# A change to a kernel

A Trainium2 kernel in raw Bass. Each change is traced through the code before it is run; then its result is given, and at the end why.

## The inputs

The reference program's inputs, by name, type and shape:

~~~text
x: float32 [512, 768]
src: int32 [8704]
dst: int32 [8704]
edge_type_3: int32 [8704]
edge_type_4: int32 [8704]
L0_gnn_W1: float32 [768, 6144]
L0_gnn_a_src1: float32 [8, 768]
L0_gnn_a_dst1: float32 [8, 768]
L0_gnn_b1: float32 [6144]
L0_gnn_W2: float32 [6144, 768]
L0_gnn_a_src2: float32 [1, 768]
L0_gnn_a_dst2: float32 [1, 768]
L0_gnn_b2: float32 [768]
L1_gnn_W1: float32 [3, 768, 768]
L1_gnn_q1: float32 [768, 4]
L1_gnn_k1: float32 [768, 4]
L1_gnn_b1: float32 [768]
L1_gnn_W2: float32 [3, 768, 768]
L1_gnn_q2: float32 [768, 1]
L1_gnn_k2: float32 [768, 1]
L1_gnn_b2: float32 [768]
L2_gnn_W1: float32 [4, 768, 768]
L2_gnn_root1: float32 [768, 768]
L2_gnn_b1: float32 [768]
L2_gnn_W2: float32 [4, 768, 768]
L2_gnn_root2: float32 [768, 768]
L2_gnn_b2: float32 [768]
L2_gnn_W3: float32 [4, 768, 768]
L2_gnn_root3: float32 [768, 768]
L2_gnn_b3: float32 [768]
L3_gnn_W1: float32 [768, 768]
L3_gnn_b1: float32 [768]
L3_gnn_W2: float32 [768, 768]
L3_gnn_b2: float32 [768]
~~~

## The kernel

This version passes the check below. Parts that the changes do not touch are left out, as marked.

~~~python
from contextlib import ExitStack
import concourse.bass as bass
import numpy as np
from concourse import mybir
F32 = mybir.dt.float32
F32R = mybir.dt.float32r
BF16 = mybir.dt.bfloat16
F16 = mybir.dt.float16
I16 = mybir.dt.int16
I32 = mybir.dt.int32
ALU = mybir.AluOpType
ACT = mybir.ActivationFunctionType
P = 128
N = 512
D = 768
E = 8704
NB = N // P
KB = D // P
HW = D // 2
# ... lines 20 to 23 left out
CH = E // P
NEG = -1.0e30
EPS_SOFTMAX = 1e-16
# ... lines 27 to 37 left out
def early_loads(nc, ctx):
    early = ctx.enter_context(nc.sbuf_tensor("early", [P, NB * D + 8 * HW], F32))
# ... lines 40 to 48 left out
def split_early(early):
    acc = early[:, 0:NB * D].rearrange("p (m f) -> p m f", m=NB)
    w_raw = early[:, NB * D:NB * D + 6 * HW].rearrange("p (t a f) -> p t a f", t=3, a=2)
    hv = early[:, NB * D + 6 * HW:NB * D + 8 * HW].rearrange("p (a f) -> p a f", a=2)
# ... lines 53 to 63 left out
def count_and_weigh(nc, shared, x, weights, attn1, bias_rows, counts, masks, flag):
    edges, wkq, hidden_bias = shared["edges"], shared["wkq"], shared["hidden_bias"]
    with ExitStack() as ctx:
        def sb(name, shape, dt):
            return ctx.enter_context(nc.sbuf_tensor(name, shape, dt))
# ... lines 69 to 73 left out
        first = sb("first", [P, CH], F32)
# ... lines 75 to 82 left out
        whole = sb("whole", [P, 2, NB, N], F32)
# ... lines 84 to 96 left out
        late = src_hot[:, 8 * NB:].rearrange("p c n -> p (c n)").bitcast(F32)
# ... lines 98 to 102 left out
        ps = ctx.enter_context(nc.psum_tensor("count_ps", [P, 2, NB, N], F32))
# ... lines 104 to 152 left out
        def _(sp):
# ... lines 154 to 164 left out
            for done, (slot, half) in enumerate(order):
                if done == 5:
                    acc, w_raw, _ = split_early(early)
# ... lines 168 to 188 left out
        def _(pool):
# ... lines 190 to 195 left out
            for group in range(last):
                pair, g = divmod(group, per_pair)
                slot = group % 2
# ... lines 199 to 224 left out
            def copy(dst, src, bias=0.0, scale=1.0):
                return nc.scalar.activation(dst, src, ACT.Copy, bias=bias, scale=scale)
# ... lines 227 to 279 left out
        def _(dve):
# ... lines 281 to 324 left out
            slot = last % 2
# ... lines 326 to 364 left out
        def _(pe):
            for group, (begin, end) in enumerate(spans):
                bank = group % 2
# ... lines 368 to 445 left out
SUM_BANK = (0, 1, 2, 3, 6, 7)
# ... lines 447 to 455 stand in the diff
def tile_at(h, s):
# ... lines 457 to 465 left out
def graph_layers(nc, shared, x, weights, attn0, attn1, attn2, bias_cols, bias_rows, counts, masks, flag, kept, out):
# ... lines 467 to 469 left out
    with ExitStack() as ctx:
        def sb(name, shape, dt):
            return ctx.enter_context(nc.sbuf_tensor(name, shape, dt))
# ... lines 473 to 476 left out
        cols_x = sb("cols_x", [P, 2, KB, N], F32R)
# ... lines 478 to 483 left out
        prob = sb("prob", [P, 2, NB, N], F32R)
        w_pair = sb("w_pair", [P, 2, 2, KB, HW], F32R)
        early, raw_in, res_in = shared["early"]
        stored, last_stored = shared["stores"]
        acc, w_raw, hv = split_early(early)
        multi = sb("multi", [P, NB * D], F32)
        mask = sb("edge_mask", [P, NB, N], BF16)
        xt = sb("xt", [P, 2, N], F32)
# ... lines 492 to 497 stand in the diff
        sel = sb("sel", [P, 3 * 8], F32R)
# ... lines 499 to 501 left out
        al = sb("al", [P, 2, 2, NB], F32)
# ... lines 503 to 505 left out
        ks1 = sb("ks1", [P, 2, REL3, HEADS1, NB], F32)
# ... lines 507 to 520 left out
        rows = [wide[i][:].rearrange("p a (m f) -> p a m f", m=NB) for i in range(3)]
# ... lines 522 to 526 left out
        prob_sets = [prob, cols_x]
        count16 = [multi[:, 1024 * r:1024 * (r + 1)].bitcast(I16).rearrange("p (m n) -> p m n", m=NB) for r in range(3)]
        vec = multi[:, 1024:1024 + 2 * D].rearrange("p (a f) -> p a f", a=2)
        vec4 = multi[:].rearrange("p (a f) -> p a f", a=NB)
        resid = multi[:].rearrange("p (m f) -> p m f", m=NB)
        scale_bc = multi[:, 1024:].rearrange("p (r n) -> p r n", r=REL4)
# ... lines 533 to 539 left out
        y_ring = [yt[:, 0], yt[:, 1], hv.rearrange("p a n -> p (a n)")[:, 0:N]]
# ... lines 541 to 552 left out
        ps = ctx.enter_context(nc.psum_tensor("ps", [P, 8, N], F32))
        consts = sem("consts")
        w_high = sem("w_high")
        w_low = sem("w_low")
        prod_done = sem("prod_done")
        tile_copied = sem("tile_copied")
        rows_ready = sem("rows_ready")
# ... lines 560 to 570 left out
        rd_done = sem("rd_done")
# ... lines 572 to 592 left out
        wt_copied = sem("late_copied")
# ... lines 594 to 610 left out
        scale_ready = sem("scale_ready")
# ... lines 612 to 616 left out
        deg_read = sem("deg_read")
# ... lines 618 to 636 left out
        def _(sp):
            def load_pass(j):
                for p in range(3):
                    sp.wait_ge(w_low, j * 3 + (p - 2))
                    sp.dma_start(w_raw[:, p], weights[bass.ds(j, 1), p]).then_inc(raw_in[p], 16)
# ... lines 642 to 648 left out
            sp.dma_start(vec, attn0[0:1].partition_broadcast(P)).then_inc(vec_in, 16)
# ... lines 650 to 671 left out
        def _(pool):
            def low_of(dst, whole, high):
                return nc.gpsimd.tensor_tensor(dst, whole, high.bitcast(F32), ALU.subtract)
# ... lines 675 to 682 stand in the diff
            nc.gpsimd.memset(sel_f, 0.0).then_inc(sel_done, 1)
            for i, first in enumerate((0, 24, 64, 88)):
                pool.wait_ge(sel_done, i + 1)
                nc.gpsimd.affine_select(out=sel_f, in_=sel_f, compare_op=ALU.not_equal, fill=1.0, base=-first,
                                        pattern=[[-1, 24]], channel_multiplier=1).then_inc(sel_done, 1)
            def probability_low(t):
                r, s = t // NB, t % NB
                pool.wait_ge(x_hi, 140 + t + 1)
                low_of(prob_sets[r % 2][:, 1, s, :], y_ring[t % 3], prob_sets[r % 2][:, 0, s, :]).then_inc(x_lo, 1)
            def relation_low(first_tile, first_pass, ahead=None):
                for r in range(REL3):
                    for u in range(8):
# ... lines 695 to 698 left out
                        pool.wait_ge(tile_copied, first_tile + 8 * r + u + 1)
                        low_of(rows[r][:, 1, m, part], hv[:, m % 2], rows[r][:, 0, m, part]).then_inc(rows_low, 1)
# ... lines 701 to 708 left out
            for i, (h, s, c) in enumerate(items):
# ... lines 710 to 714 left out
                if c is None:
                    low_of(prob[:, 1, s % 4, :], y_ring1[i % 3], prob[:, 0, s % 4, :]).then_inc(x_lo, 1)
                    if (h, s) == (HEADS1 - 1, REL3 * NB - 1):
                        weights_low(1, 3 * 39)
                        pool.wait_ge(w_low, 3 * 40)
                else:
                    f, part = PIECES[2 * h + c]
                    low_of(cols_x[part, 1, f, :], y_ring1[i % 3][part], cols_x[part, 0, f, :]).then_inc(x_lo, 1)
# ... lines 723 to 728 left out
            for i in range(8):
                m, part = i // 2, slice(i % 2 * HW, (i % 2 + 1) * HW)
                pool.wait_ge(acc_scaled, i + 1)
                nc.gpsimd.tensor_tensor(acc[:, m, part], acc[:, m, part], resid1[:, m, part], ALU.add).then_inc(resid_added, 1)
# ... lines 733 to 736 left out
        def _(pe):
            def product(j, m, left, free, value, turned=None, ready=None):
                if free is not None:
                    pe.wait_ge(free, value)
                for k in range(KB):
                    if turned is not None and m == 0:
                        pe.wait_ge(turn_lo, turned + k + 1)
                    if ready is not None:
                        pe.wait_ge(ready[0], ready[1] + k + 1)
                    if m == 0 and k % 2 == 0:
                        pe.wait_ge(w_low, j * 3 + (k // 2 + 1))
                    for a, b in ((0, 0), (0, 1), (1, 0)):
                        mm = nc.tensor.matmul(ps[:, m, 0:HW], left[:, a, k, m * P:(m + 1) * P], w_pair[:, slot_of[0], b, k, :],
                                              start=(k == 0 and a + b == 0), stop=(k == KB - 1 and a == 1))
                mm.then_inc(prod_done, 1)
# ... lines 752 to 762 left out
            def spread_uv():
                nc.tensor.matmul(ps[:, 7, :], pick[:, 0:1].to_broadcast([4, P]), q_rows, start=True, stop=True)
                nc.tensor.matmul(ps[:, 6, :], pick[:, 1:2].to_broadcast([4, P]), q_rows, start=True, stop=True).then_inc(misc_done, 1)
# ... lines 766 to 788 left out
            def weigh_weights(g, base=0):
                pe.wait_ge(wt_copied, base + g + 1)
                for unit in range(2 * g, 2 * g + 2):
# ... lines 792 to 797 left out
                                          start=(n == 0 and ft == 0), stop=end)
                    if end and t == 2:
                        mm.then_inc(wk_done, 1)
            def late_weights():
                pe.wait_ge(tile_copied, 16)
                for g in range(WT_GROUPS + 1):
                    if g < WT_GROUPS:
                        turn_weights(g)
                    if g >= 1:
                        weigh_weights(g - 1)
            def turn_late_weights():
                pe.wait_ge(wk_lo, 1)
                for k in range(KB):
                    for a in range(2):
                        column = 8 * (2 * k + a)
                        mm = nc.tensor.matmul(ps[:, 3, column:column + 8], wk_row[:, a, k * P:(k + 1) * P], sel[0:8, 0:8],
                                              start=True, stop=True)
                mm.then_inc(wk_turned, 1)
            def head(h, parity, j_rows, j_out, with_next, with_last):
                if with_next:
                    for u in range(8):
                        n, m = u // 4, u % 4
                        slot_of[0] = n
# ... lines 821 to 829 stand in the diff
                                pe.wait_ge(rd_done, h)
                            turn_source()
                        elif u == (1 if with_last else 2):
                            pe.wait_ge(q_ready, h * 2 + 1)
                            if with_last:
                                pe.wait_ge(x_pre, h * 10)
                            spread_source()
                        elif u == 6:
# ... lines 838 to 854 left out
                pe.wait_ge(rows_ready, h * 8 + 8)
# ... lines 856 to 863 left out
            def out_product(x_head, j, before, small_of=None):
                if before is tile_copied:
                    pe.wait_ge(x_lo, x_head * 10 + 10)
                for u in range(8):
# ... lines 868 to 874 left out
                    if small_of is not None:
                        h = small_of
                        if u == 0:
                            pe.wait_ge(kc_ready, h + 1)
                            pe.wait_ge(rd_done, h)
# ... lines 880 to 883 left out
                        elif u == 3:
# ... lines 885 to 888 left out
            for u in range(8):
                slot_of[0] = u // 4
# ... lines 891 to 897 stand in the diff
            for i in range(3):
# ... lines 899 to 932 left out
            def turn_last_weights():
                pe.wait_ge(wk_hi, 2)
# ... lines 935 to 943 stand in the diff
                        for a in range(2):
                            mm = nc.tensor.matmul(ps[:, 5, 2 * m:2 * m + 2], weights_of[:, a, s, m * P:(m + 1) * P], ones[:, 0:2],
                                                  start=(s + m + a == 0), stop=(s + a == NB), skip_group_check=True)
# ... lines 947 to 952 stand in the diff
                        if s == NB - 1:
                            mm.then_inc(row_done, 1)
                    if s in small:
                        small[s]()
                for m in range(NB):
                    pe.wait_ge(row_read, units + m + 1)
                    for s in range(NB):
                        for a, b in ((0, 0), (0, 1), (1, 0)):
                            mm = nc.tensor.matmul(ps[:, m, 0:HW], weights_of[:, a, s, m * P:(m + 1) * P],
# ... lines 962 to 970 stand in the diff
                        for a in range(2):
                            mm = nc.tensor.matmul(ps[:, 5, 2 * m:2 * m + 2], weights_of[:, a, s, m * P:(m + 1) * P], ones[:, 0:2],
# ... lines 973 to 987 stand in the diff
                        for a, b in ((0, 0), (0, 1), (1, 0)):
                            mm = nc.tensor.matmul(ps[:, banks[i], 0:HW], weights_of[:, a, s, m * P:(m + 1) * P],
                                                  source[:, b, s, n * HW:(n + 1) * HW],
                                                  start=(s + a + b == 0), stop=(s == NB - 1 and a == 1))
                    mm.then_inc(row_done, 1)
            def attention_tile(i):
                if i < 2:
                    pe.wait_ge(acc_added, 69 + FIRST_BANK[i])
                elif i == 4:
                    pe.wait_ge(wk_hi, 2)
# ... lines 998 to 1004 stand in the diff
                    pe.wait_ge(kc_ready, kc_count)
# ... lines 1006 to 1073 left out
            pe.wait_ge(tile_copied, 86)
            rounds = REL3 * HEADS1
            for g in range(rounds):
                h, r = g // REL3, g % REL3
                if r == 0 and h >= 2:
                    pe.wait_ge(agg_read, 48 + 2 * (h - 1))
                    pe.wait_ge(rd_done, 8 + h - 1)
                chunk0 = (0, 1, 3, 4)[h]
                if h == 0:
                    pe.wait_ge(rows_low, 8 * (r + 1))
# ... lines 1084 to 1090 stand in the diff
                    pe.wait_ge(x_lo, tile_at(h, r * NB + s) + 1)
                    begin, end = r == 0 and s == 0, r == REL3 - 1 and s == NB - 1
                    for a in range(2):
                        nc.tensor.matmul(ps[:, 4 + h % 2, :], ones[:], prob[:, a, s, :], start=(begin and a == 0), stop=(end and a == 1))
                    for c in range(2):
                        f = chunk0 + c
                        for a, b in ((0, 0), (0, 1), (1, 0)):
                            mm = nc.tensor.matmul(ps[:, 2 * (h % 2) + c, :], rows[r][:, a, s, f * P:(f + 1) * P], prob[:, b, s, :],
                                                  start=(begin and a + b == 0), stop=(end and a == 1))
                    mm.then_inc(p_used, 1)
            def first_product(j, tiles, chunks):
                for m in tiles:
                    for k in chunks:
                        if m == 0 and k % 2 == 0:
                            pe.wait_ge(w_low, j * 3 + (k // 2 + 1))
# ... lines 1106 to 1118 left out
            for r in range(REL3):
                for u in range(8):
                    n, m = u // 4, u % 4
                    slot_of[0] = n
                    if r or n:
                        pe.wait_ge(rows_ready, 64 + 8 * r + 4 * n - 4 + m + 1)
# ... lines 1125 to 1140 left out
            def last_source():
                pe.wait_ge(vb_ready, 23)
                max_round(12, 35, 0)
            def spread_last_source():
# ... lines 1145 to 1147 left out
                turn_small(uvc_of[2], 4)
            def spread_last_uv():
# ... lines 1150 to 1157 stand in the diff
            pe.wait_ge(den_read, 3)
            pe.wait_ge(rows_low, 48)
            def third_tile(i):
                if 3 <= i < 7:
# ... lines 1162 to 1168 stand in the diff
                    mm = nc.tensor.transpose(ps[:, SUM_BANK[count % KB], m * P:(m + 1) * P], cols[:, count % KB, m * P:(m + 1) * P], ident[:])
                mm.then_inc(back_done, 1)
            pe.wait_ge(small_in, 32)
            many = pe.value_load(flag_sb[0:1, 0:1], min_val=0, max_val=1)
            def edge_sums(number, cnt, back=None, scaled=cols_done, first_back=0):
                pe.wait_ge(cnt_lo, cnt)
                for f in range(KB):
# ... lines 1176 to 1178 left out
                    if number < REL4 and f == 1:
                        pe.wait_ge(deg_read, number + 1)
# ... lines 1181 to 1184 left out
                    bank = ps[:, 4 + f % 2, :]
# ... lines 1186 to 1196 left out
            def source_sums(number, cnt, split, banks):
# ... lines 1198 to 1205 left out
                for f in range(KB):
                    bank = ps[:, banks[f], :]
# ... lines 1208 to 1286 left out
            pe.wait_ge(scale_ready, REL4)
# ... lines 1288 to 1298 left out
        def _(act):
            def copy(dst, src):
                return nc.scalar.activation(dst, src, ACT.Copy)
            def split_high(j, slot, wait=True):
                for p in range(3):
                    act.wait_ge(raw_in[p], j * 16 + 16)
# ... lines 1305 to 1317 stand in the diff
                copy(q_rows[0:width, :], ps[0:width, bank, :]).then_inc(q_ready, 1)
            def copy_v(count):
# ... lines 1320 to 1328 left out
            def exponential(w, slot, bias):
                act.wait_ge(x_pre, w + 1)
                nc.scalar.activation(xt[:, slot], xt[:, slot], ACT.Exp, bias=bias).then_inc(x_exp, 1)
# ... lines 1332 to 1335 left out
            def high(w, y, dst, part=slice(0, P)):
                act.wait_ge(x_mid, w + 1)
                copy(dst, y[part]).then_inc(x_hi, 1)
            def turn(count):
                for f in range(KB):
                    act.wait_ge(turn_done, count + f + 1)
                    copy(cols_x[:, 0, f, :], ps[:, 4 + f % 4, :]).then_inc(turn_hi, 1)
# ... lines 1343 to 1345 left out
            def copy_weights(first, end, base=0):
                for g in range(first, end):
                    act.wait_ge(wt_turned, base + g + 1)
                    copy(wt_cols[g % 2], ps[:, 4 + g % 2, :]).then_inc(wt_copied, 1)
            def head(h, parity, j_rows, j_out, with_next, with_last):
# ... lines 1351 to 1357 stand in the diff
                            if not with_last:
                                split_high(j_rows + 1, 1)
                        elif u == 3:
                            split_high(j_rows + 2, 0)
                        if u == 6:
                            copy_rows(h * 5 + 3, 4)
                        elif u == 7:
# ... lines 1365 to 1369 left out
                    act.wait_ge(rows_ready, h * 8 + 16)
                    act.dma_start(vec, attn0[bass.ds(h + 2, 1)].partition_broadcast(P)).then_inc(vec_in, 16)
# ... lines 1372 to 1386 left out
                else:
# ... lines 1388 to 1391 left out
                    late = ps[:, 3, 0:16 * KB].rearrange("p (k a v) -> p k a v", k=KB, a=2)
                    for a in range(2):
                        copy(wkq[:, :, a, 8 * HEAD_R:8 * (HEAD_R + 1)], late[:, :, a, :]).then_inc(wkq_ready, 1)
                for f in range(KB + 1):
                    if f < KB:
                        elu_exponential(h * 10 + (4 + f), f % 2, y_tiles[f % 3], b_cols[:, bass.ds(h * KB + f, 1)])
# ... lines 1398 to 1404 stand in the diff
            act.dma_start(vec, attn0[1:2].partition_broadcast(P)).then_inc(vec_in, 16)
# ... lines 1406 to 1415 left out
            for m in range(NB):
                act.wait_ge(acc_added, 64 + NB + m + 1)
                copy(rows[0][:, 0, m, :], acc[:, m, :]).then_inc(rows_top, 1)
# ... lines 1419 to 1503 left out
            def exponentials(r, first=0, end=NB + 1):
                for s in range(first, end):
                    if s < NB:
                        exponential(140 + 4 * r + s, s % 2, ks1[:, 1, r, 0, s:s + 1])
                    if s >= 1:
                        high(140 + 4 * r + s - 1, y_ring[(4 * r + s - 1) % 3], prob_sets[r % 2][:, 0, s - 1, :])
# ... lines 1510 to 1512 left out
            for r in range(REL3):
                for u in range(8):
# ... lines 1515 to 1522 stand in the diff
                    if r and u == 7:
# ... lines 1524 to 1527 left out
                    elif r == 2 and u == 5:
# ... lines 1529 to 1535 stand in the diff
            act.wait_ge(prod_done, 4 * 44)
            exponentials(1)
# ... lines 1538 to 1549 left out
            def count_high(number):
# ... lines 1551 to 1555 left out
                copy(prob[:, 0], cnt16).then_inc(cnt_hi, 1)
# ... lines 1557 to 1563 left out
            def source_high(m):
                act.wait_ge(acc_ready, NB + m + 1)
                copy(rows[0][:, 0, m, :], acc[:, m, :]).then_inc(rows_high, 1)
# ... lines 1567 to 1575 left out
            def edge_high(number, dst):
                for f in range(KB):
                    t = number * KB + f
                    act.wait_ge(y_done, t + 1)
                    copy(dst[:, 0, f, :], xt[:, f % 2]).then_inc(y_hi, 1)
            def rows_back(count):
                f = count % KB
                act.wait_ge(back_done, count + 1)
                copy(rows[0][:, 0, :, f * P:(f + 1) * P], ps[:, SUM_BANK[f], :].rearrange("p (m n) -> p m n", m=NB)).then_inc(back_hi, 1)
            def finish_columns(i, j, next_weights, keep_columns):
                for f in range(KB + 1):
                    if f < KB:
                        act.wait_ge(prod_done, 4 * j + (f + 1 + (f + 1) // 3))
                        bias = hidden_bias[:, i, f:f + 1]
                        if keep_columns:
                            nc.scalar.activation(cols_x[:, 0, f, :], ps[:, SUM_BANK[f], :], ACT.Relu, bias=bias).then_inc(turn_hi, 1)
# ... lines 1592 to 1626 left out
            for m in range(NB):
                block_root(2, m)
                act.wait_ge(acc_ready, 2 * NB + m + 1)
                nc.scalar.activation(rows[0][:, 0, m, :], acc[:, m, :], ACT.Copy, scale=zc[:, 1, m:m + 1]).then_inc(rows_high, 1)
# ... lines 1631 to 1645 left out
        def _(dve):
            base, local = [0], [0]
            def mark(ins):
                local[0] += 1
                ins.then_inc(step, 1)
            def wait_steps():
                dve.wait_ge(step, base[0] + local[0])
# ... lines 1653 to 1656 left out
            def add(dst, a, b):
                return nc.vector.tensor_tensor(dst, a, b, ALU.add)
            def copy(dst, src):
                return nc.vector.tensor_copy(dst, src)
            def dot(scratch, a, b, start, total):
                return nc.vector.tensor_tensor_reduce(out=scratch, in0=a, in1=b, scale=1.0, scalar=start,
                                                      op0=ALU.mult, op1=ALU.add, accum_out=total)
            def f32(ap):
                return ap.bitcast(F32)
            def turn(count):
# ... lines 1667 to 1679 stand in the diff
                for v, (vector, total) in enumerate(dots):
                    if v >= 2:
                        wait_all_but_one()
                    if n == 0:
                        ins = dot(yt[:, v % 2, 0:HW], tile, vector[:, part], 0.0, al_part[:, v, m:m + 1])
                    else:
                        ins = dot(yt[:, v % 2, 0:HW], tile, vector[:, part], al_part[:, v, m:m + 1], total[:, m:m + 1])
                    ins.then_inc(rows_ready, 1) if v == len(dots) - 1 else mark(ins)
            def source_columns(term, scaled=None, h=0):
                high, low_part = kc[:, h, :, 0], kc[:, h, :, 1]
# ... lines 1690 to 1694 left out
                sub(low_part, term, high).then_inc(kc_ready, 1)
# ... lines 1696 to 1721 left out
            def exponent(w, slot, source, u, v, first=False):
                if not first:
                    dve.wait_ge(x_mid, w - 1)
                nc.vector.scalar_tensor_tensor(xt[:, slot], u, source, v, ALU.add, ALU.max).then_inc(x_pre, 1)
            def weigh(w, slot, y, count, before=None):
# ... lines 1727 to 1729 left out
                nc.vector.scalar_tensor_tensor(y, xt[:, slot], 1.0, count, ALU.min, ALU.mult).then_inc(x_mid, 1)
            def low(w, y, dst, high, part=slice(0, P)):
                dve.wait_ge(x_hi, w + 1)
                sub(dst, y[part], f32(high)).then_inc(x_lo, 1)
            def elu_start(read, slot, y, bank, bias, before, part=slice(0, P)):
                dve.wait_ge(x_lo, before)
                nc.vector.tensor_tensor(y[part], bank[part], r_den[part], ALU.mult).then_inc(agg_read, 1)
                dve.wait_ge(agg_read, read + 1)
                nc.vector.tensor_scalar(xt[part, slot], y[part], bias, 0.0, ALU.add, ALU.min).then_inc(x_pre, 1)
            def elu_end(w, slot, y, part=slice(0, P)):
# ... lines 1740 to 1749 stand in the diff
            dve.wait_ge(consts, 2)
            mark(nc.vector.memset(pick_f[0:2, 0:1], 1.0))
            wait_steps()
            mark(nc.vector.tensor_scalar(pick_f[:, 1:2], pick_f[:, 0:1], -1.0, 1.0, ALU.mult, ALU.add))
            wait_steps()
            mark(copy(ones[:], ones_f))
            dve.wait_ge(sel_done, 5)
            mark(nc.vector.memset(alpha[32:64, :].bitcast(F32), 0.0))
            copy(sel[:], sel_f).then_inc(sel_done, 1)
            copy(pick[:], pick_f).then_inc(consts, 1)
            dve.wait_ge(consts, 3)
# ... lines 1761 to 1767 stand in the diff
                dve.wait_ge(prod_done, j * 4 + (u + 1))
                if into_first:
                    copy(acc[:, m, part], ps[:, m, 0:HW]).then_inc(acc_added, 1)
                else:
                    add(acc[:, m, part], acc[:, m, part], ps[:, m, 0:HW]).then_inc(acc_added, 1)
            def prob_slot(h, parity, s, with_last=True):
                if s < NB:
                    exponent(h * 10 + s, s % 2, ks[:, parity, 0, s:s + 1], ps[:, 7, :], v_bc[:], first=not with_last and s < 2)
# ... lines 1776 to 1787 left out
            def head(h, parity, j_rows, j_out, with_next, with_last):
                if with_next:
# ... lines 1790 to 1792 left out
                    for u in range(8):
                        rows_tile(h + 1, 1 - parity, u)
                        if u == (2 if with_last else 3):
                            dve.wait_ge(rows_ready, h * 8 + 8 + (3 if with_last else 4))
                            small_uv(h, parity, first=not with_last)
                    dve.wait_ge(rows_ready, h * 8 + 16)
# ... lines 1799 to 1814 left out
                dve.wait_ge(rd_done, h + 1)
# ... lines 1816 to 1867 left out
            def read_denominators(misc, first):
                dve.wait_ge(misc_done, misc)
                bank = ps[:, 5, 0:2 * NB:2]
# ... lines 1871 to 2014 left out
            def product_dots(r, u):
                n, m = u // 4, u % 4
                part = slice(n * HW, (n + 1) * HW)
                dve.wait_ge(tile_copied, 88 + 8 * r + u + 1)
                dve.wait_ge(rows_ready, 64 + 8 * r + u)
                for v in range(2):
                    total = al1[:, v, r, 0, m:m + 1]
                    start = 0.0 if n == 0 else al_part[:, v, m:m + 1]
                    ins = dot(dot_scratch[v], ps[:, m, 0:HW], acc[:, v, part], start, al_part[:, v, m:m + 1] if n == 0 else total)
                    ins.then_inc(rows_ready, 1) if v else mark(ins)
                wait_steps()
# ... lines 2026 to 2046 left out
            def read_rows(r, units):
                for u in units:
# ... lines 2049 to 2053 left out
                    else:
                        add(acc[:, m, part], acc[:, m, part], ps[:, m, 0:HW]).then_inc(row_read, 1)
            dve.wait_ge(vec_in, 160)
            for r in range(REL3):
                for u in range(8):
                    if r and u == 0:
                        dve.wait_ge(mask_in, 16 * (3 + r))
# ... lines 2061 to 2069 stand in the diff
                        if r == 2:
                            greatest(1)
                            mark(relation_parts(0, mx[:]))
                            relation_parts(1, mx[:]).then_inc(uv_ready, 1)
                dve.wait_ge(rows_ready, 72 + 8 * r)
# ... lines 2075 to 2102 left out
            for m in range(NB):
                dve.wait_ge(rows_high, m + 1)
                sub(rows[0][:, 1, m, :], acc[:, m, :], f32(rows[0][:, 0, m, :])).then_inc(rows_split, 1)
            count_low(1)
            def edge_tiles(number, scale, dst, banks=(4, 5) * 3):
                for f in range(KB + 1):
                    t = number * KB + f
                    if f < KB:
# ... lines 2111 to 2113 left out
                        nc.vector.tensor_tensor(xt[:, f % 2], ps[:, banks[f], :], scale, ALU.mult).then_inc(y_done, 1)
                    if f >= 1:
                        dve.wait_ge(y_hi, t)
                        sub(dst[:, 1, f - 1, :], xt[:, (f - 1) % 2], f32(dst[:, 0, f - 1, :])).then_inc(y_lo, 1)
            def rows_back(count):
# ... lines 2119 to 2121 left out
                sub(rows[0][:, 1, :, part], ps[:, SUM_BANK[f], :].rearrange("p (m n) -> p m n", m=NB),
                    f32(rows[0][:, 0, :, part])).then_inc(back_lo, 1)
            def finish_columns(i, keep_columns):
                for f in range(KB + 1):
                    if f < KB:
                        dve.wait_ge(cols_done, KB * i + f + 1)
                        if keep_columns:
                            sub(cols_x[:, 1, f, :], cols[:, f, :], f32(cols_x[:, 0, f, :])).then_inc(turn_lo, 1)
# ... lines 2130 to 2134 left out
            for layer in range(3):
                for r in range(REL4):
# ... lines 2137 to 2145 stand in the diff
                        count_low(number + 2)
                    else:
                        dve.wait_ge(cnt_in, 16 * 17)
                        for m in range(NB):
                            ins = add(cnt16[:, m, m * P:(m + 1) * P], cnt16[:, m, m * P:(m + 1) * P], ident[:])
# ... lines 2151 to 2163 left out
            nc.vector.reciprocal(v_bc[:], v_bc[:]).then_inc(scale_ready, 1)
# ... lines 2165 to 2175 left out
            dve.wait_ge(scale_ready, 5)
            block_norm(2, last_product, scaled_rest)
            added += 8
            def gcn_tile(u, onto):
# ... lines 2180 to 2182 left out
                add(acc[:, m, part], ps[:, m, 0:HW], onto[:, m, part]).then_inc(acc_added, 1)
# ... lines 2184 to 2231 left out
~~~

## The check

Each version is built for the chip and then run in the instruction-level simulator with its race detector on. The run must end, and the outputs must be finite and agree with the reference within bounds. A version can fail by a data race, a semaphore race, a deadlock, NaN or inf, wrong values, a read of memory that it has not written, or a refusal by the build. The simulator fills memory that was never written with NaN and refuses most reads of bytes that still belong to an earlier tile.

## Change 1, to the kernel above

~~~diff
--- before.py
+++ after.py
@@ -447,9 +447,12 @@
 BLOCK_ORDER = (0, 4, 1, 5, 2, 6, 3, 7)
 SD_BASE = (0, 4, 9, 13)
 FIRST_BANK = (2, 3, 6, 7, 0, 1, 2, 3)
+FIRST_SIDE = 3
+LAST_SIDE = 2
 LAST_BANK = (4, 6, 7, 0, 1, 2, 3, 4)
 GCN_BANK = (0, 1, 4, 5, 6, 7)
-HEAD_STEPS = 18
+HEAD_STEPS = 20
+TURN_BLOCK = 32
 W_AT = 84
 PIECES = [(0, slice(0, P)), (1, slice(0, 64)), (1, slice(64, P)), (2, slice(0, P)),
           (3, slice(0, P)), (4, slice(0, 64)), (4, slice(64, P)), (5, slice(0, P))]
@@ -492,6 +495,7 @@
         yt = sb("yt", [P, 2, N], F32)
         v_bc = sb("v_bc", [P, N], F32)
         r_den = sb("r_den", [P, N], F32)
+        den_cols = sb("den_cols", [P, N // TURN_BLOCK], F32)
         alpha = sb("alpha", [P, N], F32R)
         ident = shared["ident"]
         ones = sb("ones", [P, P], F32R)
@@ -675,8 +679,9 @@
             def weights_low(slot, count):
                 for p in range(3):
                     pool.wait_ge(w_high, count + (p + 1))
-                    low_of(w_pair[:, slot, 1, 2 * p:2 * p + 2, :], w_raw[:, p],
-                           w_pair[:, slot, 0, 2 * p:2 * p + 2, :]).then_inc(w_low, 1)
+                    whole = w_raw[:, p]
+                    low_of(w_pair[:, slot, 1, 2 * p, :], whole[:, 0], w_pair[:, slot, 0, 2 * p, :])
+                    low_of(w_pair[:, slot, 1, 2 * p + 1, :], whole[:, 1], w_pair[:, slot, 0, 2 * p + 1, :]).then_inc(w_low, 1)
             weights_low(0, 0)
             pool.wait_ge(last_stored, 16 * 5)
             nc.gpsimd.memset(ones_f, 1.0).then_inc(consts, 1)
@@ -821,9 +826,9 @@
                         if n == 0:
                             if with_last:
                                 pe.wait_ge(acc_added, h * 8 + (m - 3))
-                            product(j_rows, m, cols_x, tile_copied, h * 8 + (4 + m + 1))
+                            product(j_rows, m, cols_x, rows_ready if h < 2 else tile_copied, h * 8 + (4 + m + 1))
                         else:
-                            product(j_rows + 1, m, cols_x, tile_copied, h * 8 + (8 + m + 1))
+                            product(j_rows + 1, m, cols_x, tile_copied if with_last else rows_ready, h * 8 + (8 + m + 1))
                         if u == (0 if with_last else 1):
                             pe.wait_ge(kc_ready, h + 1)
                             if with_last:
@@ -891,7 +896,7 @@
                 if u < 4:
                     product(0, u % 4, cols_x, None, 0, turned=0)
                 else:
-                    product(1, u % 4, cols_x, tile_copied, u % 4 + 1)
+                    product(1, u % 4, cols_x, rows_ready, u % 4 + 1)
             pe.wait_ge(consts, 3)
             pe.wait_ge(sel_done, 6)
             head(0, 0, 2, None, True, False)
@@ -935,9 +940,7 @@
                 for k in range(KB):
                     mm = nc.tensor.transpose(ps[:, 4, 8 * k:8 * (k + 1)], hv_rows[0:8, k * P:(k + 1) * P], ident[0:8, 0:8])
                 mm.then_inc(wk_turned, 1)
-            def row_sums(source, weights_of, x_base, first_sem, first_value, units, small=()):
-                for m in range(NB):
-                    pe.wait_ge(first_sem, first_value + m)
+            def row_sums(source, weights_of, x_base, first_sem, first_value, units, small=(), dotted=None, late=None):
                 for s in range(NB):
                     pe.wait_ge(x_lo, x_base + s + 1)
                     for m in range(NB):
@@ -947,6 +950,10 @@
                     if s == NB - 1:
                         mm.then_inc(misc_done, 1)
                     for m in range(NB):
+                        if s == 0:
+                            pe.wait_ge(first_sem, first_value + m)
+                            if dotted is not None:
+                                pe.wait_ge(rows_ready, dotted + m)
                         for a, b in ((0, 0), (0, 1), (1, 0)):
                             mm = nc.tensor.matmul(ps[:, m, 0:HW], weights_of[:, a, s, m * P:(m + 1) * P], source[:, b, s, 0:HW],
                                                   start=(s + a + b == 0), stop=(s == NB - 1 and a == 1), skip_group_check=True)
@@ -962,9 +969,11 @@
                                                   source[:, b, s, HW:D],
                                                   start=(s + a + b == 0), stop=(s == NB - 1 and a == 1))
                     mm.then_inc(row_done, 1)
-            def block_sums(source, weights_of, x_base, banks, before_tile, small=()):
-                before_tile(0)
-                before_tile(1)
+                    if m == 0 and late is not None:
+                        late()
+            def block_sums(source, weights_of, x_base, banks, side, before_tile, small=()):
+                for i in range(side):
+                    before_tile(i)
                 for s in range(NB):
                     pe.wait_ge(x_lo, x_base + s + 1)
                     for m in range(NB):
@@ -973,15 +982,17 @@
                                                   start=(s + m + a == 0), stop=(s + a == NB), skip_group_check=True)
                     if s == NB - 1:
                         mm.then_inc(misc_done, 1)
-                    for n in range(2):
+                    for i in range(side):
+                        m, n = i // 2, i % 2
                         for a, b in ((0, 0), (0, 1), (1, 0)):
-                            mm = nc.tensor.matmul(ps[:, banks[n], 0:HW], weights_of[:, a, s, 0:P], source[:, b, s, n * HW:(n + 1) * HW],
+                            mm = nc.tensor.matmul(ps[:, banks[i], 0:HW], weights_of[:, a, s, m * P:(m + 1) * P],
+                                                  source[:, b, s, n * HW:(n + 1) * HW],
                                                   start=(s + a + b == 0), stop=(s == NB - 1 and a == 1), skip_group_check=True)
                         if s == NB - 1:
                             mm.then_inc(row_done, 1)
                     if s in small:
                         small[s]()
-                for i in range(2, 2 * NB):
+                for i in range(side, 2 * NB):
                     m, n = i // 2, i % 2
                     before_tile(i)
                     for s in range(NB):
@@ -998,7 +1009,7 @@
                 elif i >= 6:
                     pe.wait_ge(row_read, i - 6 + 1)
             pe.wait_ge(rows_split, NB)
-            block_sums(rows[0], prob, 80, FIRST_BANK, attention_tile, {2: turn_last_weights})
+            block_sums(rows[0], prob, 80, FIRST_BANK, FIRST_SIDE, attention_tile, {2: turn_last_weights})
             turn(KB, ready=0)
             def max_round(kc_count, q_count, part):
                 if part == 0:
@@ -1084,7 +1095,7 @@
                 elif h == 1 and r == 0:
                     pe.wait_ge(tile_copied, 88)
                 for s in range(NB):
-                    if s == 0 and g + 2 < rounds:
+                    if s == 1 and g + 2 < rounds:
                         spread_v(g + 2)
                     elif s == 2 and g + 2 < rounds:
                         spread_u(g + 2)
@@ -1150,8 +1161,7 @@
                 pe.wait_ge(q_ready, 36)
                 spread_uv()
             pe.wait_ge(rows_low, 32)
-            pe.wait_ge(rows_ready, 88)
-            row_sums(rows[0], prob_sets[0], 140, tile_copied, 109, 8, {2: last_source, 3: spread_last_source})
+            row_sums(rows[0], prob_sets[0], 140, tile_copied, 109, 8, {2: last_source}, dotted=85, late=spread_last_source)
             pe.wait_ge(den_read, 2)
             pe.wait_ge(rows_low, 40)
             row_sums(rows[1], prob_sets[1], 144, row_read, 13, 16, {1: turn_last_uv, 2: spread_last_uv})
@@ -1162,7 +1172,7 @@
                     pe.wait_ge(row_read, 20 + LAST_BANK[i] + 1)
                 elif i == 7:
                     pe.wait_ge(row_read, 24 + 1)
-            block_sums(rows[2], prob, 148, LAST_BANK, third_tile)
+            block_sums(rows[2], prob, 148, LAST_BANK, LAST_SIDE, third_tile)
             def turn_back(ready, count):
                 pe.wait_ge(ready, count + 1)
                 for m in range(NB):
@@ -1305,13 +1315,14 @@
                     if p == 0 and wait:
                         act.wait_ge(prod_done, j * 4 - 4)
                     copy(w_pair[:, slot, 0, 2 * p:2 * p + 2, :], w_raw[:, p]).then_inc(w_high, 1)
-            def copy_tile(j, m, n, q, dst, first=False, lows=None, dots_done=None):
+            def copy_tile(j, m, n, q, dst, first=False, lows=None, dots_done=None, direct=False):
                 act.wait_ge(prod_done, j * 4 + (m + 1))
-                if not first:
+                if not first and not direct:
                     act.wait_ge(rows_ready, q - 1 if dots_done is None else dots_done)
                 if lows is not None and lows > 1:
                     act.wait_ge(rows_low, lows - 1)
-                copy(hv[:, m % 2], ps[:, m, 0:HW])
+                if not direct:
+                    copy(hv[:, m % 2], ps[:, m, 0:HW])
                 copy(dst[:, 0, m, n * HW:(n + 1) * HW], ps[:, m, 0:HW]).then_inc(tile_copied, 1)
             def copy_rows(count, width, bank=6):
                 act.wait_ge(misc_done, count)
@@ -1351,7 +1362,7 @@
                 if with_next:
                     for u in range(8):
                         n, m = u // 4, u % 4
-                        copy_tile(j_rows + n, m, n, h * 8 + (8 + u), rows[1 - parity])
+                        copy_tile(j_rows + n, m, n, h * 8 + (8 + u), rows[1 - parity], direct=not with_last)
                         if u == (0 if with_last else 1):
                             copy_rows(h * 5 + 1, 2)
                         if u == 0:
@@ -1398,7 +1409,7 @@
                     if f >= 1:
                         high(h * 10 + (4 + f - 1), y_tiles[(f - 1) % 3], cols_y[0][:, 0, f - 1, :])
             for u in range(8):
-                copy_tile(u // 4, u % 4, u // 4, u, rows[0], first=u < 2)
+                copy_tile(u // 4, u % 4, u // 4, u, rows[0], direct=True)
                 if u == 3:
                     split_high(2, 0)
             act.wait_ge(rows_ready, 8)
@@ -1515,8 +1526,11 @@
                     n, m = u // 4, u % 4
                     if r and u == 4 - r:
                         copy_rows(69 + 2 * r - 1, 2)
-                    if r == 2 and u == 7:
-                        exponentials(0, 1, 2)
+                    if r == 2 and u == 6:
+                        exponentials(0, 0, 1)
+                        exponential(141, 1, ks1[:, 1, 0, 0, 1:2])
+                    elif r == 2 and u == 7:
+                        high(140, y_ring[0], prob_sets[0][:, 0, 0, :])
                     copy_tile(38 + 2 * r + n, m, n, 88 + 8 * r + u, rows[r], first=True, lows=24 + 8 * r + u)
                     if m == 3 and 2 * r + n < 5:
                         split_high(40 + 2 * r + n, n)
@@ -1529,7 +1543,6 @@
                         copy_uv(75, uv_sets2[0])
                     elif r == 2 and u == 6:
                         copy_rows(76, 4)
-                        exponentials(0, 0, 1)
             exponentials(0, 2, NB + 1)
             act.wait_ge(rows_ready, 88)
             copy_uv(77, uv_sets2[1])
@@ -1667,13 +1680,13 @@
                 for f in range(KB):
                     dve.wait_ge(turn_hi, count + f + 1)
                     sub(cols_x[:, 1, f, :], ps[:, 4 + f % 4, :], f32(cols_x[:, 0, f, :])).then_inc(turn_lo, 1)
-            def split_tile(q, m, n, dst, dots, dotted=None):
+            def split_tile(q, m, n, dst, dots, dotted=None, direct=False):
                 dve.wait_ge(tile_copied, q + 1)
                 if dotted is not None:
                     dve.wait_ge(rows_ready, dotted)
                 elif not (isinstance(q, int) and q == 0):
                     dve.wait_ge(rows_ready, q)
-                tile = hv[:, m % 2]
+                tile = ps[:, m, 0:HW] if direct else hv[:, m % 2]
                 part = slice(n * HW, (n + 1) * HW)
                 if dst is not None:
                     sub(dst[:, 1, m, part], tile, f32(dst[:, 0, m, part]))
@@ -1740,10 +1753,17 @@
                 dve.wait_ge(x_exp, w + 1)
                 nc.vector.scalar_tensor_tensor(y[part], xt[part, slot], -1.0, y[part],
                                                ALU.add, ALU.max).then_inc(x_mid, 1)
+            def invert_columns(turned_row, guard, op):
+                mark(nc.vector.tensor_scalar(den_cols[:], turned_row.rearrange("p (b c) -> p b c", c=TURN_BLOCK)[:, :, 0],
+                                             guard, None, op))
+                wait_steps()
+                mark(nc.vector.reciprocal(den_cols[:], den_cols[:]))
+                wait_steps()
+                return nc.vector.transpose(turned_row, den_cols[:].unsqueeze(2).to_broadcast([P, N // TURN_BLOCK, TURN_BLOCK]))
             def denominators(bank):
-                mark(nc.vector.tensor_scalar(r_den[:], bank, EPS_SOFTMAX, None, ALU.add))
+                mark(nc.vector.transpose(r_den[:], bank))
                 wait_steps()
-                nc.vector.reciprocal(r_den[:], r_den[:]).then_inc(rd_done, 1)
+                invert_columns(r_den[:], EPS_SOFTMAX, ALU.add).then_inc(rd_done, 1)
             turn(0)
             dve.wait_ge(consts, 1)
             nc.vector.memset(pick_f, 0.0).then_inc(consts, 1)
@@ -1761,7 +1781,7 @@
             dve.wait_ge(sel_done, 6)
             def rows_tile(x_head, parity, u):
                 split_tile(x_head * 8 + u, u % 4, u // 4, rows[parity],
-                           [(vec[:, v], al[:, parity, v]) for v in range(2)])
+                           [(vec[:, v], al[:, parity, v]) for v in range(2)], direct=x_head < 2)
             def product_tile(j, u, into_first=False):
                 n, m = u // 4, u % 4
                 part = slice(n * HW, (n + 1) * HW)
@@ -2061,9 +2081,9 @@
                         source_columns(al1[:, 0, r - 1, 0])
                     if r == 2 and u == 6:
                         probabilities(0, 0, 2)
-                    elif r == 2 and u == 7:
+                    product_dots(r, u)
+                    if r == 2 and u == 7:
                         probabilities(0, 2, 3)
-                    product_dots(r, u)
                     if r and u == 4 - r:
                         dve.wait_ge(rows_ready, 64 + 8 * r + u + 1)
                         relation_logits(r - 1, 70 + 2 * (r - 1) + 1, 21 + r, 140)
@@ -2137,9 +2157,9 @@
                     number = 4 * layer + r
                     if layer == 0:
                         dve.wait_ge(misc_done, 84 + r + 1)
-                        nc.vector.tensor_scalar(scale_bc[:, r], ps[:, 5, :], 1.0, None, ALU.max).then_inc(deg_read, 1)
+                        nc.vector.transpose(scale_bc[:, r], ps[:, 5, :]).then_inc(deg_read, 1)
                         dve.wait_ge(deg_read, r + 1)
-                        nc.vector.reciprocal(scale_bc[:, r], scale_bc[:, r]).then_inc(scale_ready, 1)
+                        invert_columns(scale_bc[:, r], 1.0, ALU.max).then_inc(scale_ready, 1)
                         dve.wait_ge(scale_ready, r + 1)
                     edge_tiles(number, scale_bc[:, r], cols_y[r % 2])
                     if number + 1 < 3 * REL4:
~~~

### Trace

1. The hunks in order.
- Constants: FIRST_SIDE=3, LAST_SIDE=2, HEAD_STEPS 18 to 20, TURN_BLOCK=32.
- New SBUF tensor `den_cols` [128,16] F32, 64 bytes per partition.
- Pool `weights_low`: one subtract becomes two; only the second increments `w_low`.
- PE `head` and the opening loop: bank reuse waits on `rows_ready` for early heads.
- `row_sums`: bank waits move into s==0; new `dotted` and `late`.
- `block_sums`: `side` tiles run beside the sums.
- `spread_v` moves from s==0 to s==1.
- ACT `copy_tile` and DVE `split_tile` gain `direct`: ACT leaves out the copy into `hv`, and DVE reads PSUM instead of `hv`.
- ACT moves the exponentials of tiles 140 and 141; DVE moves `probabilities(0, 2, 3)` after `product_dots`.
- Denominators and degree scales are inverted through two 32x32 transposes.

2. Could a Pool reader see only half of `w_low`? The first `low_of` writes chunk 2p, the second 2p+1 and increments. The Trainium skill's GPSIMD page says cores are not synchronised between instructions, but each core serves its own 16 partitions of one and then the next, and completion needs all cores. The second's completion therefore covers the first on every core. Neither instruction reads the other's output. The operands are all [128,384] in SBUF. Closed.

3. Direct tiles, opening loop. ACT u=0: waits `prod_done` 1, copies ps[0] into rows[0] high, `tile_copied` 1. DVE u=0 waits `tile_copied` 1, then subtracts and dots from ps[0], `rows_ready` 1. PE u=4 overwrites bank 0 after `rows_ready` u%4+1 = 1; u=7 overwrites bank 3 after 4. Since `rows_ready` follows `tile_copied`, both readers are done. Each vector instruction has one PSUM input, the other being SBUF, which is legal.

4. Direct tiles, head 0. PE n=0, m=0 waits `rows_ready` 0+4+0+1 = 5, the last tile in bank 0 (u=4). For n=1, m=0 it waits 8+0+1 = 9, the first tile of x_head 1. For m=3 it waits 12, which DVE gives at u=3 before `small_uv`. At PE u=6 the product needs only 11, so no cycle shows here. Head 1, n=0 waits `rows_ready` 13 to 16: tiles u=4..7 of x_head 1, read directly. Its n=1 uses `tile_copied`, where the tiles are x_head 2.

5. Do ACT and DVE agree on who is direct? ACT uses `direct=not with_last` in head h for tiles of h+1; DVE uses `x_head < 2`. Head 0 is `head(0, 0, 2, None, True, False)`: ACT direct, x_head=1 direct. In head 1, if with_last is true, both take `hv`. The other calls of `head` are left out, as is whether h there is a Python number; `isinstance(q, int)` hints that it may not always be. On the printed lines they agree. The first `hv` write then waits `rows_ready` q-1, and no earlier direct tile uses `hv`.

6. Denominators. Is the double transpose right? The ones-matmul gives every partition d[n]. After 32x32 blocks, r_den[p,32b+c] = d[32b+p%32], the same for all c, so column c=0 suffices. den_cols[p,b] = 1/(d[32b+p%32]+eps). The broadcast, transposed by block, gives r_den[p,32b+c] = den_cols[32q+c,b] = 1/d[32b+c]. This is correct.
Ordering: transpose mark, wait; guard mark, wait; reciprocal mark, wait; last transpose carries `rd_done`. That is three marks in place of one, so HEAD_STEPS rises by 2 to 20. `den_cols` is written before its first read. The DMA page lists 32x32 blocks with both dimensions divisible by 32; 128x512 qualifies. Whether the builder takes a [128,16,32] input for a [128,512] output is not printed, and the Trainium skill does not say.

7. Degrees. `deg_read` now comes from the transpose out of ps[5], still the only read of that bank there. Then `dve.wait_ge(deg_read, r + 1)` orders it before the guard with `ALU.max`. `scale_ready` comes from the final transpose, still one increment per r. The `scale_bc` slices are 512 wide, so 16 blocks fit.

8. `row_sums`, first call. The old waits were `tile_copied` 109+m and `rows_ready` 88. Tile r=2, u=4+m gives `tile_copied` 88+16+4+m+1 = 109+m and `rows_ready` 64+16+4+m+1 = 85+m. So `dotted=85` plus m frees exactly bank m. The ones-matmuls into bank 5 come earlier, but after `x_lo` 141. For the second call `den_read` 2 stands outside and `row_read` 13+m covers bank m.

9. `late`: `spread_last_source` moves from s==3 to after m==0 of the second half. Its place after the `misc_done` of the sums is kept, so `misc_done` counts hold. That second half waits `row_read` 9 first. Would DVE need the spread before it reads unit 0? The DVE lines are left out; nothing printed closes a cycle.

10. `block_sums` with side 3: tile 2 is m=1, n=0, bank 6. `attention_tile(2)` has no branch (i<2, i==4, i>=6). Is bank 6 still being read? In the last use `spread_uv` puts one vector in bank 7 and one in bank 6, and the printed head tiles take `ps[:, 7, :]` and `v_bc[:]`. If tiles 80 to 83 use the same pair, bank 6 is finished once `v_bc` is made, before tile 80's exponent. PE waits `x_lo` 81 before the tile-2 matmul, so it follows. Bank 7 (tile 3) stays outside the side set. `turn_last_weights` at s=2 writes bank 4, clear of 2, 3, 5, 6. `row_done` order remains 0,1,2,3.., and LAST_SIDE=2 reproduces the old loop.

11. `spread_v` at s==1: it now follows the wait on `x_lo` for s=0 of round g, while `spread_u` already followed s=1. The order v, u is unchanged. A consumer for round g+2 that blocks g's s=0 would cycle; none is printed.

12. Exponentials. DVE u=6: `probabilities(0, 0, 2)` gives x_pre 141 and 142. ACT u=6 runs exp 140 and 141 before copying tile 6, so DVE's `weigh` of 140 (needs x_exp 141) proceeds, then `product_dots(2, 6)` waits `tile_copied` 111.
ACT u=7: `high(140)` waits x_mid 141, then copies tile 7; DVE `product_dots(2, 7)` waits 112. Would x_mid 141 come only from `probabilities(0, 2, 3)`, now behind that wait? `exponent` of 142 waits x_mid 141 (`w - 1`), so weigh 140 has to stand before it; the s=1 step is its natural place, though the body is left out. After the loop `exponentials(0, 2, NB + 1)` starts at exp 142 and high 141, with no tile skipped or doubled.

13. Weighing: counts, banks and marks match wherever lines are printed. No certain fault appears. The remaining risks are a cycle through unseen DVE order at `late`, and symbolic h in `h < 2`. The riskiest new access is tile 2's early write to bank 6, closed by `pe.wait_ge(x_lo, x_base + s + 1)` after `v_bc` is made. The forecast is a pass, with a deadlock as the likeliest alternative.

Verdict before the run: it passes the check (chance of passing: 66 in 100).

### Result

The version failed with a data race.

~~~text
PsumBankConflict: PSUM bank conflict (core 0): PE WRITE(ps) and the earlier DVE READ(ps) both use PSUM bank 0, partitions 0-31, and nothing orders them: the earlier instruction is DVE instruction #440 and engine PE is only synchronized with DVE instructions through #436.
Prior Instruction I-15078 : DVE TENSOR_TENSOR_REDUCE out=[dt.float32@yt_set+512:[[1024, 128], [1, 384]], dt.float32@al_set+12:[[16, 128], [1, 1]]] in=[dt.float32@ps_set:[[4096, 128], [1, 384]], dt.float32@multi_set+2176:[[3072, 128], [1, 384]], dt.float32@al_part_set+4:[[32, 128], [1, 1]], 1] isa_opcode=174 verify=True op_name=TENSOR_TENSOR_REDUCE rd1_en=True subdim=0 shape=CustomDveShape.TTSS imm2=0.0 row=1 perf_max=0 stateful=False 
Current Instruction I-2967 :  PE Matmult wait:S[late_copied]>=1 out=[dt.float32@ps_set:[[4096, 8], [1, 256]]] in=[dt.float32@r_den_set:[[512, 128], [1, 256]], dt.float32@kq_cols_set:[[48, 128], [1, 8]]] start_tensor_calc=True stop_tensor_calc=False tile_size=(128, 32) tile_position=(0, 0) 
~~~

## Trying a fix

The DVE read, instruction #440, is a dot on `ps` bank 0. Its offsets, `al_set+12` and `multi_set+2176`, mean parity 1, v=1, m=0, n=1: tile u=4 of x_head 1, whose completion raises `rows_ready` to 13. The PE matmul waiting for `late_copied` 1 is the first of `weigh_weights`, reached through `late_weights`. That function frees the product banks with `pe.wait_ge(tile_copied, 16)`, which counts only ACT's copies. This sufficed while DVE read `hv`; `direct=x_head < 2` set the fault off by making DVE read PSUM after `tile_copied`. A repair must make PE wait for DVE's eighth tile, `rows_ready` 16, before any late product. Waiting at the function's head covers all banks at once. The other printed reuses of direct banks already wait on `rows_ready`.

~~~diff
--- before.py
+++ after.py
@@ -805,5 +805,5 @@
                         mm.then_inc(wk_done, 1)
             def late_weights():
-                pe.wait_ge(tile_copied, 16)
+                pe.wait_ge(rows_ready, 16)
                 for g in range(WT_GROUPS + 1):
                     if g < WT_GROUPS:
~~~

Each direct tile raises `rows_ready` after waiting for its `tile_copied`, so 16 covers the ACT copies and DVE reads of all four banks. The wait should not close a cycle: PE has issued all eight products, and likely the spreads for `small_uv`, before `late_weights`. The later part of the run is now reached for the first time, so the broadcast transpose, the moved spreads or the early third tile in bank 6 may still hide a second fault. Chance of passing: 70 in 100.

The patched version passed the check.

The pass confirms the release at `rows_ready` 16; the patched version was not run on a chip. The patch cures the fault. Bank 0 needs only 13, so "must make PE wait for DVE's eighth tile" is stricter than the reported pair asks; the gate at the function's head also holds the turns into banks 4 and 5 until DVE's tiles are done. The call of `late_weights` and the lines of `weigh_weights` that name its banks are left out, so that the reported matmul is reached through `late_weights` was inferred; the pass bears it out. "The other printed reuses of direct banks already wait on `rows_ready`" is false: `turn_late_weights` writes bank 3 after `wk_lo` alone, likely covered by queue order behind `late_weights`, though its call is left out.

## Why change 1 failed

The Trainium skill's PSUM page gives the deciding rule: a TensorE write beside a VectorE read in one bank and quadrant raises `PSUM_COLLISION`, and the reader mostly gets wrong data. By that page the dot would do so on a chip when the two overlap (not run). Before the change, ACT's copy was the last read of each bank here, so the copy count was release enough.

The trace in hindsight. The numbers of step 4 hold, but it looked only at PE's `product` calls among the writers that follow the direct tiles. Step 13 is false where it says that counts, banks and marks match "wherever lines are printed". `late_weights` was visited by no step, though its wait is printed. Sixteen is the last tile of x_head 1, which step 5 had just shown to be direct. Step 4 had also computed `rows_ready` 13 to 16 as the true release of those tiles, and 12 as the most that the products of head 0 wait for. Searching for every remaining PE wait on `tile_copied` would have shown a gate that no longer covers DVE's read.

Step 10 closes the bank 6 access on an "if" about tiles 80 to 83. That was an inference, not a proof, although neither run reported that access, and the patched version passed with it. The deadlock named as likeliest alternative did not occur.

To carry over. When a second engine begins to read a PSUM bank directly instead of a copy, find every later writer of that bank, outside the main loop too, and check that it is ordered after the new reader and not only after the copying engine, by its own wait or by an earlier one in its queue.
